# A change to a kernel

A Trainium2 kernel in raw Bass. Each change is traced through the code before it is run; then its result is given, and at the end why.

## The inputs

The reference program's inputs, by name, type and shape:

~~~text
x: int32 [8, 512]
L0_tok_W: float32 [8000, 192]
L0_attn_time_decay: float32 [192]
L0_attn_time_first: float32 [192]
L0_attn_time_mix_k: float32 [1, 1, 192]
L0_attn_time_mix_v: float32 [1, 1, 192]
L0_attn_time_mix_r: float32 [1, 1, 192]
L0_attn_Wk: float32 [192, 192]
L0_attn_Wv: float32 [192, 192]
L0_attn_Wr: float32 [192, 192]
L0_attn_Wo: float32 [192, 192]
L0_ffn_w_router: float32 [4, 192]
L0_ffn_gamma1: float32 [192]
L0_ffn_beta1: float32 [192]
L0_ffn_w1: float32 [1344, 192]
L0_ffn_b1: float32 [1344]
L0_ffn_w2: float32 [384, 960]
L0_ffn_b2: float32 [384]
L1_attn_ln1_w: float32 [192]
L1_attn_ln1_b: float32 [192]
L1_attn_ln2_w: float32 [192]
L1_attn_ln2_b: float32 [192]
L1_attn_in_proj_w: float32 [902, 192]
L1_attn_conv_w: float32 [512, 4]
L1_attn_conv_b: float32 [512]
L1_attn_dt_bias: float32 [6]
L1_attn_A_log: float32 [6]
L1_attn_D_skip: float32 [6]
L1_attn_ssm_norm_w: float32 [384]
L1_attn_out_proj_w: float32 [192, 384]
L1_attn_fc1_w: float32 [768, 192]
L1_attn_fc2_w: float32 [192, 384]
L1_ffn_Wr: float32 [192, 8]
L1_ffn_w1: float32 [8, 192, 768]
L1_ffn_w3: float32 [8, 192, 768]
L1_ffn_w2: float32 [8, 768, 192]
L1_ffn_s1: float32 [192, 768]
L1_ffn_s3: float32 [192, 768]
L1_ffn_s2: float32 [768, 192]
~~~

## The kernel

This version passes the check below. Parts that the changes do not touch are left out, as marked.

~~~python
from contextlib import ExitStack, contextmanager
import concourse.bass as bass
from concourse import mybir
ALU = mybir.AluOpType
ACT = mybir.ActivationFunctionType
F32 = mybir.dt.float32
BF16 = mybir.dt.bfloat16
I32 = mybir.dt.int32
AX_X = mybir.AxisListType.X
P = 128
C = 192
CH = C // 2
B, T = 8, 512
# ... lines 14 to 47 left out
    def sb(name, shape, dt=F32):
        return ctx.enter_context(nc.sbuf_tensor(name, shape, dt))
# ... lines 50 to 54 left out
def bc(ap, n):
    return ap.unsqueeze(len(ap.shape)).broadcast_to([*ap.shape, n])
def setup_constants(kit):
    nc = kit.nc
    sb = tile_maker(nc, kit.ctx)
# ... lines 60 to 76 left out
def ln_stats(dve, src, stats, mv, var_eps, eps):
# ... lines 78 to 83 left out
    return dve.tensor_scalar(var_eps[:, :], mv[:, :, 1], float(eps), None, ALU.add)
# ... lines 85 to 88 left out
        last = dve.tensor_scalar(out[:, j, :], src[:, j, :], mv[:, j, 0:1], rstd[:, j:j + 1],
                                 ALU.subtract, ALU.mult)
    return last
def embed_and_time_mix(kit, a):
    nc = kit.nc
    with kit.phase() as ctx:
        sb, ps = tile_maker(nc, ctx), psum_maker(nc, ctx)
        tokens = sb("tokens", [P, NB], I32)
# ... lines 97 to 99 left out
        row_of = sb("row_of", [P, NB], I32)
        row_now = sb("row_now", [P, U, J], I32)
# ... lines 102 to 139 left out
        counted = (h0_ready, rstd_ready, xn_ready, xT_psum, xT_ready, mixed_ready, proj_psum, proj_read,
# ... lines 141 to 143 left out
        def _(sp):
            for s in counted:
# ... lines 146 to 153 left out
        def _(pool):
            pool.wait_ge(rows_ready, 1)
            with pool.Fori(0, TURNS) as t:
# ... lines 157 to 172 left out
        def _(dve):
# ... lines 174 to 180 left out
            dve.tensor_scalar(tok_tmp[:, :], tok_f[:, :], 0.0, None, ALU.is_ge)
            dve.tensor_scalar(in_vocab[:, :], tok_f[:, :], float(VOCAB), None, ALU.is_lt)
            dve.tensor_scalar(tok_f[:, :], tok_f[:, :], 0.0, float(VOCAB - 1), ALU.max, ALU.min)
# ... lines 184 to 186 left out
            with dve.Fori(0, TURNS) as t:
# ... lines 188 to 210 left out
                for u in range(U):
                    dve.drain()
                    need(dve, proj_read, t, 3 * U, 3 * u + 0)
                    for c in range(2):
                        dve.tensor_tensor_scan(omax[:, c, 1:T + 1], decay[:, c:c + 1].broadcast_to([CH, T]),
# ... lines 216 to 239 left out
                    dve.drain()
                    dve.tensor_tensor(den[:, :, :], ea, qden[:, :, 0:T], ALU.mult)
                    dve.tensor_tensor(num[:, :, :], ea, pnum[:, :, 0:T], ALU.mult)
                    dve.drain()
                    dve.tensor_tensor(den[:, :, :], den[:, :, :], eb, ALU.add)
                    dve.tensor_tensor(num[:, :, :], num[:, :, :], bv[:, :, :], ALU.add)
                    dve.drain()
                    dve.reciprocal(den[:, :, :], den[:, :, :])
                    dve.tensor_tensor(num[:, :, :], num[:, :, :], gate[:, u], ALU.mult)
                    dve.drain()
                    need(dve, out_psum, t, U, u, ago=U)
                    dve.tensor_tensor(z[:, u], num[:, :, :], den[:, :, :], ALU.mult).then_inc(z_ready, 1)
                for u in range(U):
                    need(dve, out_psum, t, U, u)
                    dve.tensor_tensor(kit.h[:, bass.ds(t * (U * J) + u * J, J), :], ps_o[:, :, 0:C], h0[:, u],
                                      ALU.add).then_inc(h_written, 1)
        @block.tensor
        def _(pe):
            pe.wait_ge(loaded, 96)
            with pe.Fori(0, TURNS) as t:
                for u in range(U):
                    need(pe, xn_ready, t, U, u)
                    need(pe, xT_ready, t, U, u, ago=1)
                    for j in range(J):
                        for c in range(2):
                            last = pe.transpose(ps_t[0:CH, c, j * P:(j + 1) * P], xn[:, u, j, c * CH:(c + 1) * CH],
                                                kit.ident[:, :])
                    last.then_inc(xT_psum, 1)
                for u in range(U):
                    need(pe, mixed_ready, t, U, u)
                    for o in range(3):
                        need(pe, proj_read, t, 3 * U, 3 * u + o, ago=2)
                        for m in range(2):
                            for c in range(2):
                                last = pe.matmul(ps_p[0:CH, (u + o) % 2, m, :], wkvr[:, o, c, m * CH:(m + 1) * CH],
                                                 mixed[:, u, o, c, :], start=c == 0, stop=c == 1)
                        last.then_inc(proj_psum, 1)
                for u in range(U):
                    need(pe, z_ready, t, U, u)
                    need(pe, h_written, t, U, u, ago=1)
                    for j in range(J):
                        for c in range(2):
                            last = pe.matmul(ps_o[:, j, 0:C], z[:, u, c, j * P:(j + 1) * P], wo[:, c, :],
                                             start=c == 0, stop=c == 1)
                    last.then_inc(out_psum, 1)
        @block.scalar
        def _(act):
            with act.Fori(0, TURNS) as t:
                for u in range(U):
                    need(act, xT_psum, t, U, u)
                    need(act, mixed_ready, t, U, u, ago=U)
                    act.activation(xT[:, u, :, 1:T + 1], ps_t[0:CH, :, :], ACT.Copy).then_inc(xT_ready, 1)
                for u in range(U):
                    for o in range(3):
                        need(act, proj_psum, t, 3 * U, 3 * u + o)
                        if o == 0:
                            need(act, z_ready, t, U, u, ago=U)
                        act.activation((kT, vT, gate)[o][:, u], ps_p[0:CH, (u + o) % 2, :, :],
                                       ACT.Sigmoid if o == 2 else ACT.Copy).then_inc(proj_read, 1)
                for u in range(U):
                    need(act, gaps_ready, t, U, u)
                    act.activation(gap_lo[:, u], gap_lo[:, u], ACT.Exp)
                    act.activation(gap_hi[:, u], gap_hi[:, u], ACT.Exp, scale=-1.0).then_inc(exps_ready, 1)
EXPERTS0 = 4
# ... lines 304 to 329 stand in the diff
    R = B * EXPERTS0
    with kit.phase() as ctx:
        sb, ps = tile_maker(nc, ctx), psum_maker(nc, ctx)
        stats = sb("b_stats", [P, U, J, 6])
        mv = sb("b_mv", [P, U, J, 2])
        var_eps = sb("b_var_eps", [P, U, J])
        rstd = sb("b_rstd", [P, U, J])
        xn = sb("b_xn", [P, U, J, C])
        xT = sb("b_xT", [CH, U, 2, T])
        w_router = sb("w_router", [CH, 2, EXPERTS0])
        probs = sb("probs", [P, NB, EXPERTS0])
        prob_rows = sb("prob_rows", [P, J, B, EXPERTS0])
        peak = sb("peak", [P, NB])
        mass = sb("mass", [P, NB])
        score = sb("score", [R, T])
        mark = sb("mark", [R, T])
        tie = sb("tie", [R, T])
        tie_rank = sb("tie_rank", [R, T])
# ... lines 348 to 356 stand in the diff
        ps_l = ps("b_ps_l", [P, U, 512])
        ps_s = ps("b_ps_s", [R, J, P])
        ps_b = ps("b_ps_b", [P, 2, J, R])
        (loaded, var_ready, rstd_ready, xn_ready, x1_kept, xT_psum, xT_ready, logit_psum, logit_read, shifted,
         exp_ready, probs_ready, score_psum, taken_ready, taken_psum) = (
            kit.sem("b_" + n) for n in (
                "loaded var_ready rstd_ready xn_ready x1_kept xT_psum xT_ready logit_psum logit_read shifted "
                "exp_ready probs_ready score_psum taken_ready taken_psum").split())
        counted = (var_ready, rstd_ready, xn_ready, x1_kept, xT_psum, xT_ready, logit_psum, logit_read)
        block = ctx.enter_context(nc.Block())
        @block.sync
        def _(sp):
            for s in counted:
                sp.sem_inc(s, U)
            sp.dma_start(w_router[:, :, :], a["w_router"]).then_inc(loaded, 16)
        @block.gpsimd
        def _(pool):
            with pool.Fori(0, TURNS) as t:
                for u in range(U):
                    need(pool, var_ready, t, U, u)
                    ln_rstd(kit, pool, rstd[:, u, :], var_eps[:, u, :]).then_inc(rstd_ready, 1)
                for u in range(U):
                    need(pool, xn_ready, t, U, u)
                    kit.apart(pool)
                    pool.tensor_copy(x1[:, bass.ds(t * (U * J) + u * J, J), :], xn[:, u]).then_inc(x1_kept, 1)
        @block.vector
        def _(dve):
            dve.memset(ones[:, :], 1.0)
            with dve.Fori(0, TURNS) as t:
                for u in range(U):
                    dve.drain()
                    ln_stats(dve, kit.h[:, bass.ds(t * (U * J) + u * J, J), :], stats[:, u], mv[:, u],
                             var_eps[:, u], 1e-5).then_inc(var_ready, 1)
                for u in range(U):
                    need(dve, rstd_ready, t, U, u)
                    need(dve, xT_psum, t, U, u, ago=U)
                    need(dve, x1_kept, t, U, u, ago=U)
                    ln_apply(dve, xn[:, u], kit.h[:, bass.ds(t * (U * J) + u * J, J), :], mv[:, u],
                             rstd[:, u]).then_inc(xn_ready, 1)
                for u in range(U):
                    need(dve, logit_psum, t, U, u)
                    dve.tensor_copy(probs[:, bass.ds(t * (U * J) + u * J, J), :], ps_l[:, u, 0:J * EXPERTS0].rearrange(
                        "p (j e) -> p j e", j=J)).then_inc(logit_read, 1)
            dve.drain()
            dve.tensor_reduce(peak[:, :], probs[:, :, :], AX_X, ALU.max)
            dve.drain()
            dve.tensor_tensor(probs[:, :, :], probs[:, :, :], bc(peak[:, :], EXPERTS0), ALU.subtract).then_inc(shifted, 1)
            dve.wait_ge(exp_ready, 1)
            dve.tensor_reduce(mass[:, :], probs[:, :, :], AX_X, ALU.add)
            dve.drain()
            dve.reciprocal(mass[:, :], mass[:, :])
            dve.drain()
            dve.tensor_tensor(prob_rows[:, :, :, :].rearrange("p j b e -> p b j e"),
                              probs[:, :, :].rearrange("p (b j) e -> p b j e", j=J),
                              bc(mass[:, :].rearrange("p (b j) -> p b j", j=J), EXPERTS0), ALU.mult)\
               .then_inc(probs_ready, 1)
# ... lines 413 to 419 stand in the diff
            dve.drain()
            dve.tensor_scalar(room[:, :], count[:, :], -1.0, float(CAP0), ALU.mult, ALU.add)
            dve.tensor_tensor_scan(tie_rank[:, :], ones[:, :], tie[:, :], 0.0, ALU.mult, ALU.add)
            dve.drain()
            dve.scalar_tensor_tensor(out=tie[:, :], in0=tie_rank[:, :], scalar=room[:, :], in1=tie[:, :],
                                     op0=ALU.is_le, op1=ALU.mult)
            dve.drain()
            dve.tensor_tensor(taken[:, 0, :], mark[:, :], tie[:, :], ALU.add)
            dve.drain()
            dve.tensor_tensor(taken[:, 1, :], taken[:, 0, :], score[:, :], ALU.mult).then_inc(taken_ready, 1)
            dve.wait_ge(taken_psum, 1)
            for e in reversed(range(EXPERTS0)):
                for w in range(2):
                    src = ps_b[:, w, :, :].rearrange("p j (b e) -> p b j e", e=EXPERTS0)[:, :, :, e]
                    dst = bands[:, w, :, e].rearrange("p (b j) -> p b j", j=J)
                    if e == EXPERTS0 - 1:
                        dve.tensor_copy(dst, src)
                    else:
                        dve.tensor_tensor(dst, src, bands[:, w, :, e + 1].rearrange("p (b j) -> p b j", j=J), ALU.add)
                dve.drain()
        @block.tensor
        def _(pe):
            pe.wait_ge(loaded, 16)
            with pe.Fori(0, TURNS) as t:
                for u in range(U):
                    need(pe, xn_ready, t, U, u)
                    need(pe, xT_ready, t, U, u, ago=1)
                    for j in range(J):
                        for c in range(2):
                            last = pe.transpose(ps_t[0:CH, c, j * P:(j + 1) * P], xn[:, u, j, c * CH:(c + 1) * CH],
                                                kit.ident[:, :])
                    last.then_inc(xT_psum, 1)
                for u in range(U):
                    need(pe, xT_ready, t, U, u)
                    need(pe, logit_read, t, U, u, ago=U)
                    for j in range(J):
                        for c in range(2):
                            last = pe.matmul(ps_l[:, u, j * EXPERTS0:(j + 1) * EXPERTS0], xT[:, u, c, j * P:(j + 1) * P],
                                             w_router[:, c, :], start=c == 0, stop=c == 1)
                    last.then_inc(logit_psum, 1)
            pe.wait_ge(probs_ready, 1)
            for j in range(J):
                last = pe.transpose(ps_s[:, j, :], prob_rows[:, j].rearrange("p b e -> p (b e)"), kit.ident[:, :])
            last.then_inc(score_psum, 1)
            pe.wait_ge(taken_ready, 1)
            for w in range(2):
                for j in range(J):
                    last = pe.transpose(ps_b[:, w, j, :], taken[:, w, j * P:(j + 1) * P], kit.ident[0:R, 0:R])
            last.then_inc(taken_psum, 1)
        @block.scalar
        def _(act):
            with act.Fori(0, TURNS) as t:
                for u in range(U):
                    need(act, xT_psum, t, U, u)
                    need(act, logit_psum, t, U, u, ago=U)
                    act.activation(xT[:, u], ps_t[0:CH, :, :], ACT.Copy).then_inc(xT_ready, 1)
            act.wait_ge(shifted, 1)
            act.activation(probs[:, :, :], probs[:, :, :], ACT.Exp).then_inc(exp_ready, 1)
HEADS, HD = 12, C // 12
MLP = 4 * C
FC1_TILES = MLP // P
QSCALE = HD ** -0.5
G3 = HEADS // 4
# ... lines 483 to 531 left out
def moe_attention_ffn(kit, a, x1, bands):
    nc = kit.nc
    with kit.phase() as ctx:
        sb, ps = tile_maker(nc, ctx), psum_maker(nc, ctx)
# ... lines 536 to 586 left out
        def _(sp):
            sp.dma_start(gamma[:, :], a["gamma1"].broadcast_to([P, C])).then_inc(loaded, 16)
            sp.dma_start(beta[:, :], a["beta1"].broadcast_to([P, C])).then_inc(loaded, 16)
            sp.dma_start(b2[:, :, :], a["b2"].broadcast_to([P, 2, C])).then_inc(loaded, 16)
# ... lines 591 to 599 left out
        def _(pool):
            def finish_y(t):
# ... lines 602 to 605 left out
                pool.tensor_tensor(y[:, :, 0:C], y[:, :, 0:C], gamma[:, :].unsqueeze(1).broadcast_to([P, J, C]), ALU.mult)
                pool.drain()
                pool.tensor_tensor(y[:, :, 0:C], y[:, :, 0:C], beta[:, :].unsqueeze(1).broadcast_to([P, J, C]), ALU.add)
# ... lines 609 to 620 left out
            def stack(t):
                for j in range(J):
# ... lines 623 to 630 left out
                    pool.tensor_copy(qs[:, :, 0:3, :], q_part[:, :, 0:1, :].broadcast_to([P, HEADS, 3, HD]))
                    pool.tensor_copy(qs[:, :, 3:5, :], q_part[:, :, 1:2, :].broadcast_to([P, HEADS, 2, HD]))
# ... lines 633 to 649 left out
        def _(dve):
# ... lines 651 to 711 left out
            def o_copy(t, k):
# ... lines 713 to 716 left out
                dve.tensor_tensor(o[:, 2 * k:2 * k + 2, :], bank(key).rearrange("p (m n) -> p m n", m=2)[:, :, 0:C],
                                  b2[:, 0:1, :].broadcast_to([P, 2, C]), ALU.add).then_inc(w_by_dve, 1)
# ... lines 719 to 795 left out
        def _(pe):
# ... lines 797 to 854 left out
            def scores(t, n):
# ... lines 856 to 928 left out
            def turn(t):
                prev, ahead = t > 0, t + 1 < B
                for n in range(NS):
                    scores(t, n)
# ... lines 933 to 1063 left out
NH, HP = 6, DI // 6
# ... lines 1065 to 1076 left out
        last, first = t >= 0, t + 1 < B
# ... lines 1078 to 1097 left out
def state_space_block(kit, a):
    nc = kit.nc
    with kit.phase() as ctx:
        sb, ps = tile_maker(nc, ctx), psum_maker(nc, ctx)
        R = J * NH
# ... lines 1103 to 1118 left out
        pick = sb("pick", [3 * 32, R, P], BF16)
        unpick = sb("unpick", [3 * 32, R, P], BF16)
        pick_half = sb("pick_half", [3 * 32, R, HP], BF16)
# ... lines 1122 to 1152 left out
        seg = sb("seg", [P, R, P])
# ... lines 1154 to 1181 left out
        def count(k, t, i):
# ... lines 1183 to 1186 left out
        def _(sp):
            for dst, src in ((lnw[:, :, :], a["ln12"]), (wz[:, :, :], a["wz"]),
                             (wx[:, :, :], a["wx"]), (conv_w[:, :, :], a["conv_w"]), (conv_b[:, :], a["conv_b"]),
                             (dt_bias[:, :], a["dt_bias"].broadcast_to([P, NH])),
                             (neg_a[:, :], a["a_log"].broadcast_to([P, NH])),
# ... lines 1192 to 1202 left out
        def _(pool):
# ... lines 1204 to 1208 left out
            def make():
# ... lines 1210 to 1215 left out
                pool.affine_select(out=upto[:, :], in_=ones[:, :], compare_op=ALU.is_ge, fill=0.0, base=0,
                                   pattern=[[1, P]], channel_multiplier=-1).then_inc(made, 1)
                pool.affine_select(out=past[:, :], in_=ones[:, :], compare_op=ALU.is_ge, fill=0.0, base=-1,
                                   pattern=[[-1, P]], channel_multiplier=1).then_inc(made, 1)
                pool.affine_select(out=after16[:, :, :], in_=after16[:, :, :], compare_op=ALU.is_ge, fill=LOWEST_LOG,
                                   base=0, pattern=[[0, 4], [1, P]], channel_multiplier=-1).then_inc(made, 1)
                for w in range(3):
                    for n, (dst, one) in enumerate(((pick, 1.0), (unpick, -1.0), (pick_half, 1.0))):
                        if w > 0:
                            pool.wait_ge(made, 9 + 3 * (w - 1) + n)
                        pool.affine_select(out=dst[:, :, :], in_=dst[:, :, :], compare_op=ALU.not_equal, fill=one,
                                           base=32 * w, pattern=[[1, R], [0, dst.shape[2]]], channel_multiplier=-1)\
                            .then_inc(made, 1)
            def turn(t):
# ... lines 1230 to 1237 left out
                if begins:
                    u = t + 1
                    for j in range(J):
                        pool.wait_ge(by_dve["xt"], count("xt", u, j))
# ... lines 1242 to 1248 left out
        def _(dve):
# ... lines 1250 to 1269 left out
            def step_1(t):
                key = ("dt", t, 0)
                dve.wait_ge(w_psum, place[key] + 1)
                dve.tensor_tensor(dt[:, :, :], bank(key)[:, 0:R].rearrange("p (j h) -> p j h", j=J),
                                  dt_bias[:, :].unsqueeze(1).broadcast_to([P, J, NH]), ALU.add).then_inc(by_dve["dt"], 1)
# ... lines 1275 to 1289 left out
            def step_3(t):
# ... lines 1291 to 1300 left out
                dve.tensor_tensor(dt_d[:, :, :], dt[:, :, :], neg_a[:, :].unsqueeze(1).broadcast_to([P, J, NH]), ALU.mult)
                dve.drain()
                dve.tensor_scalar(log_a[:, :, 0:R], dt_d[:, :, :].rearrange("p j h -> p (j h)").unsqueeze(1)
                                  .broadcast_to([P, 3, R]), LOWEST_LOG, None, ALU.max).then_inc(log_ready, 1)
# ... lines 1305 to 1316 left out
            def conv_tile(t, i):
                m = XORDER[i]
                dve.wait_ge(by_act["x"], count("x", t, i))
# ... lines 1320 to 1326 left out
            def times_cb(t, j):
                dve.wait_ge(by_act["cb"], count("cb", t, 0))
                dve.wait_ge(by_act["row"], count("row", t, (NH * j + NH - 1) // 4))
                here = seg[:, NH * j:NH * j + NH, :]
                dve.tensor_tensor(here, here, cb[:, j:j + 1, :].broadcast_to([P, NH, P]), ALU.mult).then_inc(mt_ready, 1)
            def times_c(t, j):
                dve.wait_ge(c_moved, 32 * (t + 1))
                dve.wait_ge(by_act["ec"], count("ec", t, j))
                dve.tensor_tensor(spread_c[:, j], spread_c[:, j], c_twice[:, (j + 1) * P:(j + 2) * P].unsqueeze(1)
                                  .broadcast_to([P, KD, P]), ALU.mult).then_inc(spread_ready, 1)
# ... lines 1337 to 1353 left out
            def gated(t, m):
                if m == 0:
                    dve.wait_ge(y_psum, J * t + J)
                dve.wait_ge(by_act["z"], count("z", t, m))
# ... lines 1358 to 1361 left out
            def mean_square(t):
                dve.wait_ge(by_act["sq"], count("sq", t, J - 1))
# ... lines 1364 to 1384 left out
            def times_gate(t, m):
                key = ("a", t, m)
                dve.wait_ge(w_psum, place[key] + 1)
                dve.wait_ge(by_act["g"], count("g", t, m))
# ... lines 1389 to 1443 left out
            dve.memset(log_a[:, :, R:32], 0.0)
# ... lines 1445 to 1455 left out
        def _(pe):
            def free(key):
                n = place[key]
                if n >= SHARES:
                    k, t, i = order[n - SHARES]
                    for read in (by_act, by_dve):
                        if k in read:
                            pe.wait_ge(read[k], count(k, t, i))
# ... lines 1464 to 1473 left out
            def steps(t):
                key = ("dt", t, 0)
                pe.wait_ge(by_act["y"], count("y", t, 1))
# ... lines 1477 to 1489 left out
            def running_sums(t):
# ... lines 1491 to 1493 left out
                flat = log_a[:, 0, 0:R]
                pe.matmul(bank(key)[:, 0:R], ones[:, :], flat, start=True, stop=True)
                pe.matmul(bank(key)[:, R:2 * R], past[:, :], flat, start=True, stop=True)
# ... lines 1497 to 1509 left out
            def spread_plain(t, n):
                key = ("ec", t, n)
                free(key)
                flat = pick_half[:, :, :].rearrange("p r d -> p (r d)")
                for m in range(KD):
                    r = NH * (n + 1) + 2 * m
                    last = pe.matmul(bank(key)[:, m * P:(m + 1) * P], flat[:, r * HP:(r + 2) * HP], parts[:, :],
# ... lines 1517 to 1542 left out
            def new_state(t, j):
                key = ("new", t, j)
                if j == 0:
                    pe.wait_ge(by_act["bt"], count("bt", t, 0))
# ... lines 1547 to 1554 left out
            def chunk(t, j):
                pe.wait_ge(mt_ready, J * t + j + 1)
                pe.wait_ge(by_dve["xt"], count("xt", t, j))
# ... lines 1558 to 1584 left out
            def output(k, t, half):
                key = (k, t, half)
                src, w = (yy, w_out) if k == "out" else (f, wf2)
                if k == "o":
                    pe.wait_ge(by_dve["a"], count("a", t, KD - 1))
# ... lines 1590 to 1596 left out
            def hidden(k, t, m):
                key = (k, t, m)
                if k == "g" and m == 0:
                    pe.wait_ge(by_act["y2"], count("y2", t, 1))
# ... lines 1601 to 1659 left out
        def _(act):
# ... lines 1661 to 1686 left out
            def squares(t, j):
# ... lines 1688 to 1692 left out
                act.activation(got, got, ACT.Square, accum_out=ms[:, j:j + 1]).then_inc(by_act["sq"], 1)
            def decay(t):
# ... lines 1695 to 1699 left out
                for i in range(2):
                    here = slice(i * DS, (i + 1) * DS)
                    act.activation(whole[here], bank(key)[here, 0:R].rearrange("p (j m i) -> p j m i", j=J, m=KD)[:, :, :, i],
                                   ACT.Exp)
                act.activation(to_end[:, :, :].rearrange("p j h -> p (j h)"), bank(key)[:, R:2 * R], ACT.Exp)\
# ... lines 1705 to 1777 left out
CAP = 1280
SLOTS = E8 * CAP
NOWHERE = float(1 << 20)
LO = P // E8
HALF = P // 2
CW = C + HALF
class SharedExpert:
    def __init__(self, kit, a, x1, ctx, batch0):
        sb, ps = tile_maker(kit.nc, ctx), psum_maker(kit.nc, ctx)
# ... lines 1787 to 1799 left out
        self.counted = (self.x_ready, self.xT_psum, self.xT_ready, self.g_psum, self.g_ready, self.u_psum,
                        self.f_ready, self.o_psum, self.h_done) = [
            kit.sem(n + m) for m in "x_ready xT_psum xT_ready g_psum g_ready u_psum f_ready o_psum h_done".split()]
    def sync(self, sp):
        for x in self.counted:
# ... lines 1805 to 1823 left out
    def tensor(self, pe):
# ... lines 1825 to 1854 left out
        with pe.Fori(1, self.turns) as t:
            turn(t)
        outputs(self.turns - 1, 0)
    def scalar(self, act):
        with act.Fori(0, self.turns) as t:
# ... lines 1860 to 1869 left out
def norm_and_router(kit, a, x1, logits):
    nc = kit.nc
    with kit.phase() as ctx:
        sb, ps = tile_maker(nc, ctx), psum_maker(nc, ctx)
# ... lines 1874 to 1892 left out
        def _(pool):
            with pool.Fori(0, TURNS) as t:
# ... lines 1895 to 1904 left out
        def _(dve):
            with dve.Fori(0, TURNS) as t:
                for u in range(U):
                    dve.drain()
                    ln_stats(dve, kit.h[:, bass.ds(t * (U * J) + u * J, J), :], stats[:, u], mv[:, u],
                             var_eps[:, u], 1e-5).then_inc(s["var_ready"], 1)
                for u in range(U):
                    need(dve, s["rstd_ready"], t, U, u)
                    need(dve, s["xT_psum"], t, U, u, ago=U)
                    need(dve, s["x1_kept"], t, U, u, ago=U)
                    ln_apply(dve, xn[:, u], kit.h[:, bass.ds(t * (U * J) + u * J, J), :], mv[:, u],
                             rstd[:, u]).then_inc(s["xn_ready"], 1)
                for u in range(U):
                    need(dve, s["logit_psum"], t, U, u)
                    dve.tensor_copy(logits[:, bass.ds(t * (U * J) + u * J, J), :],
                                    ps_l[:, u, 0:J * E8].rearrange("p (j e) -> p j e", j=J)).then_inc(s["logit_read"], 1)
        @block.tensor
        def _(pe):
            pe.wait_ge(loaded, 16)
            with pe.Fori(0, TURNS) as t:
                for u in range(U):
                    need(pe, s["xn_ready"], t, U, u)
                    need(pe, s["xT_ready"], t, U, u, ago=U)
                    for j in range(J):
                        for c in range(2):
                            last = pe.transpose(ps_t[0:CH, u, c, j * P:(j + 1) * P], xn[:, u, j, c * CH:(c + 1) * CH],
                                                kit.ident[:, :])
                    last.then_inc(s["xT_psum"], 1)
                for u in range(U):
                    need(pe, s["xT_ready"], t, U, u)
                    need(pe, s["logit_read"], t, U, u, ago=U)
                    for j in range(J):
                        for c in range(2):
                            last = pe.matmul(ps_l[:, u, j * E8:(j + 1) * E8], xT[:, u, c, j * P:(j + 1) * P],
                                             wr[:, c, :], start=c == 0, stop=c == 1)
                    last.then_inc(s["logit_psum"], 1)
        @block.scalar
        def _(act):
            with act.Fori(0, TURNS) as t:
                for u in range(U):
                    need(act, s["xT_psum"], t, U, u)
                    need(act, s["logit_psum"], t, U, u, ago=U)
                    act.activation(xT[:, u], ps_t[0:CH, u, :, :], ACT.Copy).then_inc(s["xT_ready"], 1)
def choose_slots(kit, logits, weight, slot):
    nc = kit.nc
    with kit.phase() as ctx:
        sb, ps = tile_maker(nc, ctx), psum_maker(nc, ctx)
        V = [P, NB, E8]
        probs, probs2, mark8, rank8 = sb("r_probs", V), sb("r_probs2", V), sb("r_mark8", V), sb("r_rank8", V)
        hot = [sb("r_hot0", V), sb("r_hot1", V)]
        score = sb("r_score", V)
        order = sb("order", [P, E8])
        peak = sb("r_peak", [P, 2, NB])
        mass = sb("r_mass", [P, NB])
        slot_f = sb("slot_f", [P, 2, NB])
        rows = sb("r_rows", [P, 2, P])
        mark = sb("r_mark", [P, 2, P])
        tie = sb("r_tie", [P, 2, P])
        rank = sb("r_rank", [P, 2, P])
        ones = sb("r_ones", [P, P])
        same = sb("same", [P, P])
        before = sb("before", [P, P])
        hotT = sb("hotT", [E8, P])
        first_i = sb("first_i", [E8, 1], I32)
# ... lines 1969 to 1977 stand in the diff
        ps_c = ps("r_ps_c", [P, 512])
        ps_r = ps("r_ps_r", [P, 2, P])
        ps_k = ps("r_ps_k", [P, 512])
        made, made_f, same_psum, same_ready, before_ready, shifted, exp_ready = kit.sems(
            "r_made r_made_f r_same_psum r_same_ready r_before_ready r_shifted r_exp_ready")
        score_ready, rows_psum, counted, total_ready, more_counted, more_total, slots_ready, slots_psum = kit.sems(
            "r_score_ready r_rows_psum r_counted r_total_ready r_more_counted r_more_total r_slots_ready r_slots_psum")
        block = ctx.enter_context(nc.Block())
        @block.gpsimd
        def _(pool):
            for e in range(E8):
                pool.memset(order[:, e:e + 1], float(E8 - e))
            pool.memset(ones[:, :], 1.0)
            pool.memset(hotT[:, :], 0.0).then_inc(made, 1)
            pool.wait_ge(made, 1)
            pool.affine_select(out=hotT[:, :].rearrange("e (b f) -> e b f", f=E8),
                               in_=hotT[:, :].rearrange("e (b f) -> e b f", f=E8), compare_op=ALU.not_equal,
                               fill=1.0, base=0, pattern=[[0, LO], [-1, E8]], channel_multiplier=1)
            pool.iota(first_i[:, :], pattern=[[0, 1]], base=-1, channel_multiplier=CAP).then_inc(made, 1)
            pool.wait_ge(same_ready, 1)
            pool.affine_select(out=before[:, :], in_=same[:, :], compare_op=ALU.is_gt, fill=0.0, base=0,
                               pattern=[[1, P]], channel_multiplier=-1).then_inc(before_ready, 1)
        @block.vector
# ... lines 2001 to 2006 stand in the diff
            dve.tensor_reduce(peak[:, 0, :], logits[:, :, :], AX_X, ALU.max)
            dve.drain()
            dve.tensor_tensor(probs[:, :, :], logits[:, :, :], bc(peak[:, 0, :], E8), ALU.subtract).then_inc(shifted, 1)
            dve.wait_ge(exp_ready, 1)
            dve.tensor_reduce(mass[:, :], probs[:, :, :], AX_X, ALU.add)
            dve.drain()
            dve.reciprocal(mass[:, :], mass[:, :])
            dve.drain()
            dve.tensor_tensor(probs[:, :, :], probs[:, :, :], bc(mass[:, :], E8), ALU.mult)
            dve.drain()
            for k, p in enumerate((probs, probs2)):
                dve.tensor_reduce(peak[:, k, :], p[:, :, :], AX_X, ALU.max)
                dve.drain()
                dve.tensor_tensor(mark8[:, :, :], p[:, :, :], bc(peak[:, k, :], E8), ALU.is_equal)
                dve.drain()
                dve.tensor_tensor(mark8[:, :, :], mark8[:, :, :], order[:, :].unsqueeze(1).broadcast_to(V), ALU.mult)
                dve.drain()
                dve.tensor_reduce(mass[:, :], mark8[:, :, :], AX_X, ALU.max)
                dve.drain()
                dve.tensor_tensor(hot[k][:, :, :], mark8[:, :, :], bc(mass[:, :], E8), ALU.is_equal)
                dve.drain()
                if k == 0:
                    dve.scalar_tensor_tensor(out=probs2[:, :, :], in0=hot[0][:, :, :], scalar=-4.0, in1=probs[:, :, :],
                                             op0=ALU.mult, op1=ALU.add)
                    dve.drain()
            dve.tensor_tensor(mass[:, :], peak[:, 0, :], peak[:, 1, :], ALU.add)
            dve.drain()
            dve.tensor_scalar(mass[:, :], mass[:, :], 1e-9, None, ALU.max)
            dve.drain()
            dve.reciprocal(mass[:, :], mass[:, :])
            dve.drain()
            dve.tensor_tensor(weight[:, :, :], peak[:, :, :], mass[:, :].unsqueeze(1).broadcast_to([P, 2, NB]), ALU.mult)
            dve.drain()
            dve.tensor_tensor(score[:, :, :], hot[0][:, :, :], bc(weight[:, 0, :], E8), ALU.mult)
            dve.tensor_tensor(mark8[:, :, :], hot[1][:, :, :], bc(weight[:, 1, :], E8), ALU.mult)
            dve.tensor_tensor(rank8[:, :, :], hot[0][:, :, :], hot[1][:, :, :], ALU.add)
            dve.drain()
            dve.tensor_tensor(score[:, :, :], score[:, :, :], mark8[:, :, :], ALU.add)
            dve.drain()
            dve.scalar_tensor_tensor(out=score[:, :, :], in0=rank8[:, :, :], scalar=-1.0, in1=score[:, :, :],
                                     op0=ALU.add, op1=ALU.add).then_inc(score_ready, 1)
# ... lines 2048 to 2060 stand in the diff
            dve.tensor_scalar(tie[:, :, :], rows[:, :, :], kth, None, ALU.is_equal)
            dve.wait_ge(more_total, 1)
            dve.tensor_scalar(room[:, :], ps_k[:, 1:2], -1.0, float(CAP), ALU.mult, ALU.add)
            def ranks(src, n):
                dve.drain()
                for hi in range(2):
                    last = dve.tensor_tensor_scan(rank[:, hi, :], ones[:, :], src[:, hi, :], 0.0, ALU.mult, ALU.add)
                last.then_inc(more_counted, 1)
                dve.wait_ge(more_total, n)
                dve.tensor_copy(offset[:, :], ps_k[:, 2:4])
                dve.drain()
                for hi in range(2):
                    dve.tensor_scalar(rank[:, hi, :], rank[:, hi, :], offset[:, hi:hi + 1], None, ALU.add)
                dve.drain()
            ranks(tie, 2)
            dve.scalar_tensor_tensor(out=tie[:, :, :], in0=rank[:, :, :], scalar=room[:, :], in1=tie[:, :, :],
                                     op0=ALU.is_le, op1=ALU.mult)
            dve.drain()
            dve.tensor_tensor(mark[:, :, :], mark[:, :, :], tie[:, :, :], ALU.add)
            ranks(mark, 3)
            dve.tensor_scalar(rank[:, :, :], rank[:, :, :], first_slot[:, :], -NOWHERE, ALU.add, ALU.add)
            dve.drain()
            dve.tensor_tensor(rank[:, :, :], rank[:, :, :], mark[:, :, :], ALU.mult)
            dve.drain()
            dve.tensor_scalar(rank[:, :, :], rank[:, :, :], NOWHERE, None, ALU.add).then_inc(slots_ready, 1)
            dve.wait_ge(slots_psum, 1)
            dve.tensor_copy(rank8[:, :, :], ps_r[:, :, :].rearrange("p a (b e) -> p (a b) e", e=E8))
            dve.drain()
            for k in range(2):
                dve.tensor_tensor(mark8[:, :, :], hot[k][:, :, :], rank8[:, :, :], ALU.mult)
                dve.drain()
                dve.tensor_reduce(slot_f[:, k, :], mark8[:, :, :], AX_X, ALU.add)
                dve.drain()
            dve.tensor_copy(slot[:, :, :], slot_f[:, :, :])
            dve.scalar_tensor_tensor(out=weight[:, :, :], in0=slot_f[:, :, :], scalar=float(SLOTS), in1=weight[:, :, :],
                                     op0=ALU.is_lt, op1=ALU.mult)
        @block.tensor
        def _(pe):
            pe.wait_ge(made_f, 1)
            pe.matmul(ps_c[:, 0:P], hotT[:, :], hotT[:, :], start=True, stop=True)
            pe.matmul(ps_c[:, P:P + 1], hotT[:, :], first_f[:, :], start=True, stop=True).then_inc(same_psum, 1)
            pe.wait_ge(score_ready, 1)
            for hi in range(2):
                last = pe.transpose(ps_r[:, hi, :], score[:, hi * LO:(hi + 1) * LO, :].rearrange("p b e -> p (b e)"),
# ... lines 2105 to 2113 stand in the diff
                pe.wait_ge(more_counted, n)
                pe.matmul(ps_k[:, 2:3], before[:, :], rank[:, 0, P - 1:P], start=True, stop=True)
                pe.matmul(ps_k[:, 3:4], before[:, :], rank[:, 1, P - 1:P], start=True, stop=False)
                pe.matmul(ps_k[:, 3:4], same[:, :], rank[:, 0, P - 1:P], start=False, stop=True)\
                  .then_inc(more_total, 1)
            pe.wait_ge(slots_ready, 1)
            for hi in range(2):
                last = pe.transpose(ps_r[:, hi, :], rank[:, hi, :], kit.ident[:, :])
            last.then_inc(slots_psum, 1)
        @block.scalar
        def _(act):
            act.wait_ge(shifted, 1)
            act.activation(probs[:, :, :], probs[:, :, :], ACT.Exp).then_inc(exp_ready, 1)
def deal_out(kit, a, x1, slot, dealt):
    nc = kit.nc
    ZC = SLOTS // E8 * CW // P
    with kit.phase() as ctx:
        sb = tile_maker(nc, ctx)
        zeros = sb("zeros", [P, ZC])
        rows = sb("s_rows", [P, U, J, CW])
        where = sb("s_where", [P, U, 2, J], I32)
        zeroed, cleared, rows_ready, where_ready = kit.sems("s_zeroed s_cleared s_rows_ready s_where_ready")
        scattered = [kit.pool_dma_sem(f"s_scattered{u}") for u in range(U)]
        shared = SharedExpert(kit, a, x1, ctx, 0)
        block = ctx.enter_context(nc.Block())
        @block.sync
        def _(sp):
            shared.sync(sp)
            sp.wait_ge(zeroed, 1)
            for e in range(E8):
                sp.dma_start(dealt[e * CAP:(e + 1) * CAP, :].rearrange("(p r) c -> p (r c)", p=P), zeros[:, :])\
                  .then_inc(cleared, 16)
        @block.vector
        def _(dve):
            dve.memset(zeros[:, :], 0.0).then_inc(zeroed, 1)
            shared.vector(dve, 0, first=True)
            with dve.Fori(1, TURNS) as t:
                shared.vector(dve, t)
            shared.vector_end(dve)
        @block.tensor
        def _(pe):
            shared.tensor(pe)
        @block.scalar
        def _(act):
            shared.scalar(act)
        @block.gpsimd
        def _(pool):
            pool.wait_ge(cleared, 16 * E8)
            with pool.Fori(0, TURNS) as t:
                for u in range(U):
                    pool.tensor_copy(where[:, u], slot[:, :, bass.ds(t * (U * J) + u * J, J)]).then_inc(where_ready, 1)
                    pool.tensor_copy(rows[:, u], x1[:, bass.ds(t * (U * J) + u * J, J), :]).then_inc(rows_ready, 1)
                for u in range(U):
                    pool.wait_ge(where_ready, t * U + (u + 1))
                    pool.wait_ge(rows_ready, t * U + (u + 1))
                    kit.apart(pool)
                    for k in range(2):
                        for j in range(J):
                            pool.indirect_dma_start(
                                out=dealt, out_offset=bass.IndirectOffsetOnAxis(ap=where[:, u, k, j:j + 1], axis=0),
                                in_=rows[:, u, j, :], in_offset=None, bounds_check=SLOTS - 1, oob_is_err=False
                            ).then_inc(scattered[u], 16)
                for u in range(U):
                    pool.wait_ge(scattered[u], t * (2 * J * 16) + 2 * J * 16)
# ... lines 2178 to 2180 left out
CHUNKS = CAP // (CB * P)
CT = CB * P
def routed_experts(kit, a, dealt, done):
    nc = kit.nc
    NC = U * CHUNKS
    with kit.phase() as ctx:
        sb, ps = tile_maker(nc, ctx), psum_maker(nc, ctx)
# ... lines 2188 to 2206 left out
        def _(sp):
# ... lines 2208 to 2212 left out
            def turn(t, last=False):
                for n in range(NC):
# ... lines 2215 to 2219 left out
                    sp.dma_start(x[:, n % 2], dealt[bass.ds((t * U + u) * CAP + k * CT, CT), :].rearrange(
                        "(b p) c -> p b c", p=P)).then_inc(x_in[n % 2], 16)
            load_expert(0, 0)
            with sp.Fori(0, TURNS - 1) as t:
# ... lines 2224 to 2226 left out
        def _(pool):
            with pool.Fori(0, TURNS) as t:
                for n in range(NC):
                    u, k = n // CHUNKS, n % CHUNKS
                    need(pool, s["o_ready"], t, NC, n)
                    pool.dma_start(done[bass.ds((t * U + u) * CAP + k * CT, CT), :].rearrange("(b p) c -> p b c", p=P),
# ... lines 2233 to 2238 left out
        def _(pe):
# ... lines 2240 to 2291 left out
            with pe.Fori(1, TURNS - 1) as t:
# ... lines 2293 to 2296 left out
        def _(act):
# ... lines 2298 to 2313 left out
            with act.Fori(0, TURNS - 1) as t:
# ... lines 2315 to 2317 left out
        def _(dve):
# ... lines 2319 to 2337 left out
            with dve.Fori(1, TURNS) as t:
                turn(t)
            o_copy(TURNS - 1, NC - 1)
def gather_and_store(kit, a, x1, weight, slot, done, out):
    nc = kit.nc
    with kit.phase() as ctx:
        sb = tile_maker(nc, ctx)
        where = sb("g_where", [P, U, 2, J], I32)
# ... lines 2346 to 2353 left out
        def _(pool):
            with pool.Fori(0, TURNS) as t:
# ... lines 2356 to 2370 left out
        def _(dve):
# ... lines 2372 to 2384 left out
            with dve.Fori(1, TURNS) as t:
# ... lines 2386 to 2396 left out
        def _(sp):
# ... lines 2398 to 2400 left out
            with sp.Fori(0, TURNS) as t:
# ... lines 2402 to 2415 left out
def lm_tower(nc, a, out):
    with ExitStack() as ctx:
# ... lines 2418 to 2429 left out
        if PHASES > 3:
# ... lines 2431 to 2434 left out
            slot = sb("slot", [P, 2, NB], I32)
# ... lines 2436 to 2445 left out
def lay_out(i):
# ... lines 2447 to 2449 left out
    def rows(w):
# ... lines 2451 to 2457 left out
    w1[0:CH] = rows(np.asarray(i["L0_ffn_w1"]).T)
# ... lines 2459 to 2461 left out
    return {
# ... lines 2463 to 2467 left out
        "wkvr": np.stack([rows(np.asarray(i[f"L0_attn_W{n}"]).T) for n in "kvr"], axis=1),
        "wo": rows(np.asarray(i["L0_attn_Wo"]).T),
        "w_router": rows(np.asarray(i["L0_ffn_w_router"]).T),
# ... lines 2471 to 2477 left out
        "wz": rows(np.concatenate([in_proj[:, 0:DI], in_proj[:, DI + 4 * P:]], axis=1)),
        "wx": rows(in_proj[:, DI:DI + 4 * P]),
# ... lines 2480 to 2486 left out
        "wf1": rows(np.asarray(i["L1_attn_fc1_w"]).T),
        "wr": rows(np.asarray(i["L1_ffn_Wr"])),
# ... lines 2489 to 2506 left out
~~~

## The check

Each version is built for the chip and then run in the instruction-level simulator with its race detector on. The run must end, and the outputs must be finite and agree with the reference within bounds. A version can fail by a data race, a semaphore race, a deadlock, NaN or inf, wrong values, a read of memory that it has not written, or a refusal by the build. The simulator fills memory that was never written with NaN and refuses most reads of bytes that still belong to an earlier tile. The race detector takes semaphore waits and drains, with what follows from them, as order. Queue order serves between TensorE's matmuls and transposes, except in the row-tile case below; on another engine it does not order a compute instruction's write after an earlier compute instruction's read, whatever the distance. It also counts as data races, when nothing orders them, two engines on one PSUM bank and 32-partition quadrant, reads included; two matmuls from different row tiles of one tiling mode into one bank and quadrant; and two Pool instructions in which different Q7 cores both read or both write the same 16 partitions, the cores being counted from each operand's start partition. A wait on an engine's compute instruction covers its earlier compute instructions. Most reads of SBUF or PSUM bytes last written under another tensor's name are refused, padding included.

## Change 1, to the kernel above

~~~diff
--- before.py
+++ after.py
@@ -304,26 +304,17 @@
 CAP0 = T // 2
 BANDS = ((0, 24), (24, 48), (48, 96), (96, 192))
 TOP_BIT = 29
-def kth_largest(dve, rows, scores, bits, cand, bit, count, keep, mark, k, total=None):
-    dve.memset(bits[:, :], 0)
-    dve.memset(bit[:, :], 1 << TOP_BIT)
+QUARTS = (TOP_BIT + 1) // 2
+def kth_largest(dve, scores, cand, drop, count, mark, k):
+    dve.memset(cand[:, :], 1 << TOP_BIT)
     dve.drain()
-    with dve.Fori(0, TOP_BIT + 1) as step:
-        dve.tensor_tensor(cand[:, :], bits[:, :], bit[:, :], ALU.bitwise_or)
+    for b in range(TOP_BIT, -1, -1):
+        dve.tensor_scalar(mark, scores, cand[:, :].bitcast(F32), 0.0, ALU.is_ge, ALU.add, accum_out=count[:, :])
         dve.drain()
-        last = dve.tensor_scalar(mark, scores, cand[:, :].bitcast(F32), 0.0, ALU.is_ge, ALU.add,
-                                 accum_out=count[:, :])
-        if total is None:
-            dve.drain()
-            counted = count
-        else:
-            counted = total(dve, step, last)
-        dve.tensor_scalar(keep[:, :], counted[:, :], float(k), None, ALU.is_ge)
+        dve.tensor_scalar(drop[:, :], count[:, :], float(k), float(1 << b), ALU.is_lt, ALU.mult)
         dve.drain()
-        dve.tensor_tensor(keep[:, :], keep[:, :], bit[:, :], ALU.mult)
-        dve.tensor_scalar(bit[:, :], bit[:, :], 1, None, ALU.logical_shift_right)
-        dve.drain()
-        dve.tensor_tensor(bits[:, :], bits[:, :], keep[:, :], ALU.bitwise_or)
+        dve.scalar_tensor_tensor(out=cand[:, :], in0=cand[:, :], scalar=(1 << b) >> 1, in1=drop[:, :],
+                                 op0=ALU.bitwise_or, op1=ALU.bitwise_xor)
         dve.drain()
 def route_tokens(kit, a, x1, bands):
     nc = kit.nc
@@ -348,9 +339,7 @@
         taken = sb("taken", [R, 2, T])
         ones = sb("b_ones", [R, T])
         bits = sb("bits", [R, 1], I32)
-        cand = sb("cand", [R, 1], I32)
-        bit = sb("bit", [R, 1], I32)
-        keep = sb("keep", [R, 1], I32)
+        drop = sb("drop", [R, 1], I32)
         count = sb("count", [R, 1])
         room = sb("room", [R, 1])
         ps_t = ps("b_ps_t", [P, 2, T])
@@ -413,7 +402,7 @@
             dve.wait_ge(score_psum, 1)
             dve.tensor_copy(score[:, :], ps_s[:, :, :])
             dve.drain()
-            kth_largest(dve, R, score[:, :], bits, cand, bit, count, keep, mark[:, :], CAP0)
+            kth_largest(dve, score[:, :], bits, drop, count, mark[:, :], CAP0)
             kth = bits[:, :].bitcast(F32)
             dve.tensor_scalar(mark[:, :], score[:, :], kth, 0.0, ALU.is_gt, ALU.add, accum_out=count[:, :])
             dve.tensor_scalar(tie[:, :], score[:, :], kth, None, ALU.is_equal)
@@ -1969,9 +1958,13 @@
         first_f = sb("first_f", [E8, 1])
         first_slot = sb("first_slot", [P, 1])
         bits = sb("r_bits", [P, 1], I32)
-        cand = sb("r_cand", [P, 1], I32)
-        bit = sb("r_bit", [P, 1], I32)
-        keep = sb("r_keep", [P, 1], I32)
+        cand = sb("r_cand", [P, 3], I32)
+        next3 = sb("r_next3", [P, 3], I32)
+        three = sb("r_three", [P, QUARTS, 3], I32)
+        add = sb("r_add", [P, 1], I32)
+        above = sb("r_above", [P, 1])
+        reach = sb("r_reach", [P, 3])
+        count3 = sb("r_count3", [P, 3])
         count = sb("r_count", [P, 1])
         room = sb("r_room", [P, 1])
         offset = sb("r_offset", [P, 2])
@@ -2001,6 +1994,9 @@
         def _(dve):
             dve.wait_ge(made, 2)
             dve.tensor_copy(first_f[:, :], first_i[:, :]).then_inc(made_f, 1)
+            for q in range(QUARTS):
+                for n in range(3):
+                    dve.memset(three[:, q, n:n + 1], (n + 1) << (TOP_BIT - 1 - 2 * q))
             dve.wait_ge(same_psum, 1)
             dve.tensor_copy(same[:, :], ps_c[:, 0:P])
             dve.tensor_copy(first_slot[:, :], ps_c[:, P:P + 1]).then_inc(same_ready, 1)
@@ -2048,13 +2044,28 @@
             dve.wait_ge(rows_psum, 1)
             dve.tensor_copy(rows[:, :, :], ps_r[:, :, :])
             dve.drain()
-            def total(dve, step, last):
-                last.then_inc(counted, 1)
-                dve.wait_ge(total_ready, step + 1)
-                return ps_k[:, 0:1]
             flat = rows[:, :, :].rearrange("p a b -> p (a b)")
             mark_flat = mark[:, :, :].rearrange("p a b -> p (a b)")
-            kth_largest(dve, P, flat, bits, cand, bit, count, keep, mark_flat, CAP, total)
+            dve.memset(bits[:, :], 0)
+            dve.tensor_copy(cand[:, :], three[:, 0, :])
+            dve.drain()
+            for q in range(QUARTS):
+                for n in range(3):
+                    last = dve.tensor_scalar(mark_flat, flat, cand[:, n:n + 1].bitcast(F32), 0.0, ALU.is_ge, ALU.add,
+                                             accum_out=count3[:, n:n + 1])
+                last.then_inc(counted, 1)
+                if q + 1 < QUARTS:
+                    dve.tensor_tensor(next3[:, :], three[:, q + 1, :], bits[:, :].broadcast_to([P, 3]), ALU.bitwise_or)
+                dve.wait_ge(total_ready, q + 1)
+                dve.tensor_scalar(reach[:, :], ps_k[:, 4:7], float(CAP), 0.0, ALU.is_ge, ALU.add,
+                                  accum_out=above[:, :])
+                dve.drain()
+                dve.tensor_scalar(add[:, :], above[:, :], float(1 << (TOP_BIT - 1 - 2 * q)), None, ALU.mult)
+                dve.drain()
+                if q + 1 < QUARTS:
+                    dve.tensor_tensor(cand[:, :], next3[:, :], add[:, :].broadcast_to([P, 3]), ALU.bitwise_or)
+                dve.tensor_tensor(bits[:, :], bits[:, :], add[:, :], ALU.bitwise_or)
+                dve.drain()
             kth = bits[:, :].bitcast(F32)
             dve.tensor_scalar(mark_flat, flat, kth, 0.0, ALU.is_gt, ALU.add, accum_out=count[:, :])\
                .then_inc(more_counted, 1)
@@ -2105,9 +2116,9 @@
                                     kit.ident[:, :])
             last.then_inc(rows_psum, 1)
             pe.wait_ge(before_ready, 1)
-            with pe.Fori(0, TOP_BIT + 1) as step:
-                pe.wait_ge(counted, step + 1)
-                pe.matmul(ps_k[:, 0:1], same[:, :], count[:, :], start=True, stop=True).then_inc(total_ready, 1)
+            for q in range(QUARTS):
+                pe.wait_ge(counted, q + 1)
+                pe.matmul(ps_k[:, 4:7], same[:, :], count3[:, :], start=True, stop=True).then_inc(total_ready, 1)
             pe.wait_ge(more_counted, 1)
             pe.matmul(ps_k[:, 1:2], same[:, :], count[:, :], start=True, stop=True).then_inc(more_total, 1)
             for n in (2, 3):
~~~

### Trace

1. Hunks in order.
 - `kth_largest`: the 30-trip `Fori` becomes an unrolled loop. `bits`, `bit`, `keep` and `total` give way to `cand`, `drop` and `count`. `QUARTS = 15` is new.
 - `route_tokens` buffers: `cand`, `bit`, `keep` out, `drop` [32,1] I32 in.
 - Its call: `bits` is passed as `cand`.
 - `choose_slots` buffers: `cand` [P,3], `next3`, `three` [P,15,3], `add`, `above`, `reach`, `count3`.
 - VectorE preamble: 45 memsets into `three`.
 - VectorE search: 15 rounds of two bits each, semaphores `counted` and `total_ready`, PSUM `ps_k[:, 4:7]`.
 - TensorE: 15 unrolled matmuls `same` x `count3` into `ps_k[:, 4:7]`.

2. Does the one-bit search compute the same number? At b=29, `cand` = 2^29. `mark` gets score >= cand, and `count` its sum. `drop` = (count < 256) * 2^29, a power of two that fp32 holds exactly, written as I32. Then `cand` = (cand | 2^28) ^ drop: bit 28 goes in as the next trial and bit 29 goes out if the count fell short. At b=15 the trial bit is 2^15 and 2^14 is set for the next trip. At b=0 `(1 << b) >> 1` is 0, so only bit 0 may be dropped. The result is the largest pattern with count >= k, as before. `kth = bits` reads that same buffer.

3. Is the new `scalar_tensor_tensor` legal? Both ops are bitwise, and `cand` and `drop` are I32. The immediate is a Python int up to 2^28. The Trainium skill's page on DVE scalar operands states that in bit-vector mode an immediate is a raw 32-bit pattern, unconverted. The passing code gave an int immediate to a shift in `tensor_scalar`, but not to this instruction. How the builder encodes it here is not printed; the printed facts favour a correct value. `in0` and `out` coincide exactly, element for element.

4. Ordering in that function. `memset(cand)` is followed by a drain. `count` is written, drained, read, and drained again after the next instruction before being rewritten. `drop` is written, drained, read, drained. `cand` is read by the compare, and two drains lie between that and its write. `mark` is rewritten once per trip, with three drains between. The final drain precedes the read of `kth`.

5. `three`. Value (n+1) << (28 - 2q): q=0 gives 2^28, 2^29, 3*2^28; q=7 gives 1, 2, 3 times 2^14; q=14 gives 1, 2, 3. Each has at most two significant bits, so an fp32 path is exact in both memset and `tensor_copy`. All 45 columns are written before any read, and many drains (the first ones around `peak`) lie between. `tensor_copy(cand, three[:, 0, :])` and `memset(bits)` are followed by `dve.drain()`.

6. Round q=0. Three `tensor_scalar` instructions fill `count3[:, 0..2]`; the last increments `counted` to 1. TensorE waits for 1, and a wait on an engine's compute instruction covers its earlier compute instructions, so all three columns are seen. The matmul [P,P] x [P,3] gives three totals and increments `total_ready` to 1. VectorE waits for 1. `reach` is total >= 1280 per column, and `above` sums it through op1 add, the same accumulator form as the old count. The thresholds rise, so the count of those reached is the two-bit digit 0 to 3. `add` = digit * 2^28, exact. `cand` = next3 | add, where `next3` = three[1] | bits(0). `bits` |= add.

7. Middle and last rounds. At q=7, `next3` uses `three[:, 8, :]` and the digit unit is 2^14. At q=14 both `q + 1 < QUARTS` guards skip, the unit is 2^0, and `bits` is complete. The waits are 15 and 15 against 15 increments on each semaphore, so neither side is left waiting. Old bits and new digits never overlap, so OR is exact.

8. Cross-engine reuse. `count3` is rewritten in round q+1 after `wait_ge(total_ready, q + 1)`, which only the completed matmul meets. `ps_k` is rewritten only after `counted` reaches q+2, and VectorE drained after reading columns 4:7 before that increment. After q=14 the matmul into column 1 waits on `more_counted`, raised after the last drain. That orders the bank in both directions. Each `start=True` matmul is complete in itself; column 3's open group comes later and is not cut by these clears.

9. VectorE hazards within a round. `next3` reads `bits`, which was last written before a drain. `bits` is rewritten after two drains. `cand` is read by three compares and written after two drains. `cand` and `bits` both read `add` and write different buffers. `add`, `above`, `reach` and `next3` each have drains before reuse.

10. Does writing `mark_flat` three times with no drain between race? The three instructions write the same 256 columns in VectorE queue order. Drains and waits are the detector's stated order, and queue order is disclaimed for a write after a read, so this write-after-write is doubtful. Its values are dead: the later `is_gt` write replaces them after a drain. The passing code shows what the detector accepts in practice: `dve.tensor_tensor(keep..., bit...)` is directly followed by `dve.tensor_scalar(bit...)`. Likewise `in_vocab` reads `tok_f` and the next line overwrites `tok_f`. Those undrained reuses passed, though they are not write-after-write. The Trainium skill's VectorE page says that the next op does not start until the pipe empties, yet warns that this does not secure a read after write. No read of `mark` lies between these writes. The point stays open, leaning harmless.

11. Operands. `reach` takes a single PSUM input, fp32, and writes SBUF. `cand[:, n:n+1].bitcast(F32)` is a [P,1] pointer scalar, fp32. The `[P, 3]` broadcasts are step-0 reads of SBUF I32. The removed wait per bit, `total_ready` against `step + 1`, is replaced by one wait per round. Space grows by only a few hundred bytes per partition.

12. Weighing. Arithmetic, semaphore counts and bank order close. The riskiest new access is the triple undrained write of `mark_flat`, which would be a data race if the detector rejects same-engine write-after-write; second is the encoding of the integer immediate. For the data that matters, `last.then_inc(counted, 1)` and `dve.wait_ge(total_ready, q + 1)` close the exchange. The forecast is a pass, with a data race as the main alternative.

Verdict before the run: it passes the check (chance of passing: 69 in 100).

### Result

The version failed with a data race.

~~~text
RaceCondition: Single-core race (core 0)
WRITE(r_mark) without proper synchronization with prior op WRITE(r_mark) which is DVE instruction #2476, but this WRITE is only synchronized with DVE instructions through #2475.
Prior Instruction I-14377 : DVE TensorScalarPtr out=[dt.float32@r_mark_set:[[256, 128], [1, 256]], dt.float32@r_count3_set:[[3, 128], [1, 1]]] in=[dt.float32@r_rows_set:[[256, 128], [1, 256]], dt.float32@r_cand_set:[[3, 128], [1, 1]], 0] op0=AluOpType.is_ge reverse0=False op1=AluOpType.add reverse1=False apply_transpose=False is_tensor_scalar_addr=False is_scalar_tensor_tensor=False is_tensor_tensor_scan=False negate_second_output=False 
Current Instruction I-14378 : DVE TensorScalarPtr out=[dt.float32@r_mark_set:[[256, 128], [1, 256]], dt.float32@r_count3_set+1:[[3, 128], [1, 1]]] in=[dt.float32@r_rows_set:[[256, 128], [1, 256]], dt.float32@r_cand_set+1:[[3, 128], [1, 1]], 0] op0=AluOpType.is_ge reverse0=False op1=AluOpType.add reverse1=False apply_transpose=False is_tensor_scalar_addr=False is_scalar_tensor_tensor=False is_tensor_tensor_scan=False negate_second_output=False 
~~~

## Trying a fix

Step 10 found this doubt. I-14377 (`r_count3`, `r_cand` column 0) is VectorE #2476; I-14378 (`+1`) rewrites `r_mark` while synchronized only through #2475. Each compare needs a drain before it; no other printed place in the change writes the same bytes twice undrained.

~~~diff
--- before.py
+++ after.py
@@ -2052,4 +2052,5 @@
             for q in range(QUARTS):
                 for n in range(3):
+                    dve.drain()
                     last = dve.tensor_scalar(mark_flat, flat, cand[:, n:n + 1].bitcast(F32), 0.0, ALU.is_ge, ALU.add,
                                              accum_out=count3[:, n:n + 1])
~~~

A drain now stands before all three compares of every round, so each write of `r_mark` follows the completed one before it. Semaphore counts stay at 15 and 15, no buffer is added, and `last` still names the third compare. The other accesses of a round already have drains or waits. What remains is a wrong value from the integer immediate of `scalar_tensor_tensor` in `kth_largest`, which the race may have hidden. A pass is likely. Chance of passing: 82 in 100.

The patched version passed the check.

The run confirms that the drains remove the race; the patched version was not run on a chip. They order the writes themselves, so the patch cures the fault. "Each compare needs a drain before it" is false: those at n = 1 and n = 2 do, while n = 0 already follows `dve.drain()`, so a drain only where `n > 0` would do. Given up is the undrained run of three compares.

## Why change 1 failed

The rule that decides the case is the check's own: on VectorE, waits and drains make order, and adjacency in the queue does not order two writes of the same bytes. In the replaced loop `mark` was written once per trip, with drains or the `total_ready` wait before the next write.

On a chip no harm follows, by the code: nothing reads these marks. The totals go through `count3`, and the later `is_gt` write replaces `mark_flat` after a drain. No chip run was made.

The trace in hindsight. Step 10 went wrong in its weighing. It found the triple write to `mark_flat`, then left it "open, leaning harmless". It assumed that dead values and undrained reuses in the passing code would carry over to the detector, which judges access order and not whether a value is used. Both precedents, `keep` reading `bit` before `bit` is shifted and `in_vocab` reading `tok_f` before it is overwritten, are writes after reads, as the step itself conceded. They say nothing about two overlapping writes.

Step 12 named the riskiest access and a data race as the main alternative, but still forecast a pass. It leaned on `then_inc(counted, 1)` and `wait_ge(total_ready, q + 1)`, which order rounds and not the three writes inside one. Step 2 calls `drop` a power of two; it is that or zero. The semaphore counts of steps 7 and 8 hold. The patched version passes with the integer immediate that step 12 ranked second, so that risk did not show in the check.

To carry over. When one VectorE pass per drain becomes several back-to-back passes, check every output of each instruction, including an elementwise result that exists only because its accumulator is wanted. Under this detector, two VectorE writes to the same bytes with neither a drain nor a wait to order them race even if nothing reads those bytes; writes to different columns of one tile, as into `count3`, do not.
